# A change to a kernel

A Trainium2 kernel in Tile for eight cores. Each change is traced through the code before it is run; then its result is given, and at the end why.

## The inputs

From the reference program:

~~~python
kernel_name = 'mk_adaln_d1_jaxref_r8_a389e4'
~~~

The reference program's inputs, by name, type and shape, before any split over the cores:

~~~text
L0_attn_x: bfloat16 [16, 512, 128]
L0_attn_wq: bfloat16 [128, 128]
L0_attn_bq: bfloat16 [128]
L0_attn_wk: bfloat16 [128, 128]
L0_attn_bk: bfloat16 [128]
L0_attn_wv: bfloat16 [128, 128]
L0_attn_bv: bfloat16 [128]
L0_attn_wo: bfloat16 [128, 128]
L0_attn_bo: bfloat16 [128]
L0_ffn_gate_w: bfloat16 [8, 128]
L0_ffn_w1: bfloat16 [8, 128, 128]
L0_ffn_w2: bfloat16 [8, 128, 128]
L0_ffn_w3: bfloat16 [8, 128, 128]
L0_ffn_w1s: bfloat16 [1, 128, 128]
L0_ffn_w2s: bfloat16 [1, 128, 128]
L0_ffn_w3s: bfloat16 [1, 128, 128]
L0_c: bfloat16 [16, 128]
L0_wmod: bfloat16 [128, 768]
~~~

## The kernel

This version passes the check below.

~~~python
from contextlib import ExitStack
from concourse import bass_isa, mybir
import concourse.bass as bass
import concourse.tile as tile
from concourse.libnrt import ArmIdentity
from concourse.replica_groups import get_dma_mask_from_physical
F32 = mybir.dt.float32
BF16 = mybir.dt.bfloat16
ACTF = mybir.ActivationFunctionType
ALU = mybir.AluOpType
AX = mybir.AxisListType
ET = mybir.EngineType
PSUM = bass.MemoryType.PSUM
NB = 2
S = 512
D = 128
H = 16
NW = 8
PAD = 32
NE = 8
BIG = -1.0e30
L_HI, L_LO = 1.0e28, 1.0e-30
SHIFT = 40.0
EPS = 1e-5
SCALE = 8 ** -0.5
NC = 8
ARMS = 256
def _chip(k):
    a = ArmIdentity(k, n=ARMS)
    return [m for m in range(ARMS) if m // 128 == k // 128 and ArmIdentity(m, n=ARMS).pa.rid == a.pa.rid]
_ROUTES = {}
def _route(k, rank):
    if (k, rank) not in _ROUTES:
        src = ArmIdentity(k, n=ARMS).pa
        to = next(a.pa for a in (ArmIdentity(m, n=ARMS) for m in _chip(k)) if a.logical % NC == rank)
        _ROUTES[k, rank] = to, (get_dma_mask_from_physical(src.phys, to.phys) if src.phys != to.phys else 0)
    return _ROUTES[k, rank]
def input_shard_spec():
    c8 = ("core_a", "core_b", "hbm")
    return {"L0_attn_x": (c8, None, None), "L0_c": (c8, None)}
def kernel(tc, ins, outs):
    with ExitStack() as ctx:
        _body(ctx, tc, tc.nc, ins, outs[0])
def _body(ctx, tc, nc, ins, out):
    ent = ctx.enter_context
    cst = ent(tc.tile_pool(name="cst", bufs=1))
    wk = ent(tc.tile_pool(name="wk", bufs=2))
    sp = ent(tc.tile_pool(name="sp", bufs=2, space=PSUM))
    mp = ent(tc.tile_pool(name="mp", bufs=2, space=PSUM))
    pp = ent(tc.tile_pool(name="pp", bufs=2, space=PSUM))
    V, A, T, G = nc.vector, nc.scalar, nc.tensor, nc.gpsimd
    def ct(name, shape, dt=BF16):
        return cst.tile(shape, dt, name=name)
    x = ins["L0_attn_x"]
    xl0 = ct("xl0", [128, 4, D])
    xt = [ct(f"xt{b}", [128, 4, D]) for b in range(NB)]
    cc_ = ct("cc", [128, 2])
    cols = ct("cols", [128, 4])
    gwT = ct("gwT", [128, 8])
    wmod = ct("wmod", [128, 768])
    wsq = ct("wsq", [128, 4, 128])
    w1 = ct("w1", [128, NE + 1, 128])
    w2 = ct("w2", [128, NE + 1, 128])
    w3 = ct("w3", [128, NE + 1, 128])
    ident = ct("ident", [128, 128])
    sel = ct("sel", [128, 64])
    amask = ct("amask", [128, 3, 128])
    bmask = ct("bmask", [128, 8, 64])
    hmask = ct("hmask", [128, 8], F32)
    hmaskw = ct("hmaskw", [128, 8, 64])
    ones1 = ct("ones1", [1, 128])
    onesq = ct("onesq", [128, 128])
    zer = ct("zer", [128, 512])
    epst = ct("epst", [128, 1], F32)
    colf = ct("colf", [128, 4], F32)
    mod = ct("mod", [128, 6, 2], F32)
    gsc = ct("gsc", [128, 2, 2], F32)
    wT = ct("wT", [128, 4, 128])
    sc = ct("sc", [128, 2], F32)
    schi = ct("schi", [128, 2])
    sclo = ct("sclo", [128, 2])
    woG = [ct(f"woG{b}", [128, 128]) for b in range(NB)]
    w2G = [ct(f"w2G{b}", [128, NE + 1, 128]) for b in range(NB)]
    gbr = ct("gbr", [128, 2, 128])
    brow = [ct(f"brow{b}", [1, 128]) for b in range(NB)]
    hT = [ct(f"hT{b}", [128, S + 2 * PAD]) for b in range(NB)]
    kT = [ct(f"kT{b}", [128, S + 2 * PAD]) for b in range(NB)]
    q = [ct(f"q{b}", [128, S]) for b in range(NB)]
    qx = [ct(f"qx{b}", [128, NW, 8, 64]) for b in range(NB)]
    vt = [ct(f"vt{b}", [128, NW, 8, 18]) for b in range(NB)]
    onz = [ct(f"onz{i}", [128, 2, 8, 16]) for i in range(2)]
    rla = ct("rla", [128, NB, NW, 8], F32)
    oT = [ct(f"oT{b}", [128, S]) for b in range(NB)]
    y = [ct(f"y{b}", [128, 4, 128], F32) for b in range(NB)]
    h2T = [ct(f"h2T{b}", [128, 4, 128]) for b in range(NB)]
    gg = [ct(f"gg{b}", [128, 4, 2, 128]) for b in range(NB)]
    gT = [ct(f"gT{b}", [128, 2, 512]) for b in range(NB)]
    gbs = [ct(f"gbs{b}", [128, NE + 1, 512]) for b in range(NB)]
    xg = [ct(f"xg{b}", [128, NE + 1, 512]) for b in range(NB)]
    ob = [ct(f"ob{b}", [128, 4, 128]) for b in range(NB)]
    xh = {k: ct(f"xh{k}", [128, 4, 128]) for k in ("a0", "a1", "m0", "m1")}
    st = {k: ct(f"st{k}", [128, 4, 6], F32) for k in xh}
    mv = {k: ct(f"mv{k}", [128, 4, 2], F32) for k in xh}
    rs = {k: ct(f"rs{k}", [128, 4], F32) for k in xh}
    nm = {k: ct(f"nm{k}", [128, 4], F32) for k in xh}
    def dma(o, i):
        nc.sync.dma_start(out=o, in_=i)
    def loads():
        xa = x[0].rearrange("(j p) d -> p j d", p=128)
        dma(xl0[:, 0:2], xa[:, 0:2])
        dma(cc_[:], ins["L0_c"].rearrange("b d -> d b"))
        dma(wmod[:, 0:256], ins["L0_wmod"][:, 0:256])
        dma(xl0[:, 2:4], xa[:, 2:4])
        dma(wsq[:, 0, :], ins["L0_attn_wq"][:, :])
        dma(wsq[:, 1, :], ins["L0_attn_wk"][:, :])
        dma(cols[:, 0:1], ins["L0_attn_bq"].rearrange("(d o) -> d o", o=1))
        dma(cols[:, 1:2], ins["L0_attn_bk"].rearrange("(d o) -> d o", o=1))
        dma(wsq[:, 2, :], ins["L0_attn_wv"][:, :])
        dma(xt[1][:], x[1].rearrange("(p j) d -> p j d", j=4))
        dma(wmod[:, 256:768], ins["L0_wmod"][:, 256:768])
        dma(wsq[:, 3, :], ins["L0_attn_wo"][:, :])
        dma(cols[:, 2:3], ins["L0_attn_bv"].rearrange("(d o) -> d o", o=1))
        dma(cols[:, 3:4], ins["L0_attn_bo"].rearrange("(d o) -> d o", o=1))
        dma(xt[0][:], x[0].rearrange("(p j) d -> p j d", j=4))
        dma(gwT[:], ins["L0_ffn_gate_w"].rearrange("e d -> d e"))
        for t, n in ((w1, "w1"), (w3, "w3"), (w2, "w2")):
            dma(t[:, 0, :], ins["L0_ffn_" + n + "s"][0])
            dma(t[:, 1:9, :], ins["L0_ffn_" + n].rearrange("e d h -> d e h"))
    def consts1():
        V.memset(zer[:], 0.0)
        V.memset(epst[:], EPS)
        G.memset(ident[:], 0.0)
        G.affine_select(out=ident[:], in_=ident[:], pattern=[[-1, 128]], compare_op=ALU.not_equal,
                        fill=1.0, base=0, channel_multiplier=1)
        V.memset(ones1[:], 1.0)
        V.memset(onesq[:], 1.0)
        V.memset(amask[:, 1, :], SHIFT / SCALE / -BIG)
        V.tensor_tensor(sel[:], ident[:, 0:64], ident[:, 64:128], ALU.add)
        V.tensor_scalar(bmask[:], sel[:].unsqueeze(1).to_broadcast([128, 8, 64]), BIG, None, ALU.mult)
        for hb in (0, 64):
            am = amask[hb:hb + 64, 1, :]
            G.affine_select(out=am, in_=am, pattern=[[1, 128]], compare_op=ALU.is_ge,
                            fill=1.0, base=0, channel_multiplier=-1)
            G.affine_select(out=am, in_=am, pattern=[[-1, 128]], compare_op=ALU.is_ge,
                            fill=1.0, base=64, channel_multiplier=1)
        for t in (hT[0], kT[0]):
            G.memset(t[:, 0:PAD], 0.0)
            G.memset(t[:, PAD + S:], 0.0)
        G.tensor_copy(amask[:, 0, :], amask[:, 1, :])
        G.memset(amask[:, 0, 0:32], 1.0)
        G.tensor_copy(amask[:, 2, :], amask[:, 1, :])
        G.memset(amask[:, 2, 96:128], 1.0)
        for b in range(NB):
            G.memset(vt[b][:, :, :, 16:17], 1.0)
            V.memset(gg[b][:], 0.0)
        for t in onz:
            G.memset(t[:], 0.0)
        for t in (hT[1], kT[1]):
            G.memset(t[:, 0:PAD], 0.0)
            G.memset(t[:, PAD + S:], 0.0)
    def consts2():
        V.tensor_reduce(hmask[:], sel[:].rearrange("p (j d) -> p j d", d=8), AX.X, ALU.add)
        V.tensor_copy(hmaskw[:], hmask[:].unsqueeze(2).to_broadcast([128, 8, 64]))
    def bn(k, src, js):
        for j in js:
            V.bn_stats(st[k][:, j, :], src[:, j, :])
    def aggr(k, js):
        for j in js:
            V.bn_aggr(mv[k][:, j, :], st[k][:, j, :])
    def rstd(k, js):
        sl = slice(js[0], js[-1] + 1)
        A.activation(rs[k][:, sl], mv[k][:, sl, 1], ACTF.Ln, bias=epst[:])
        A.activation(rs[k][:, sl], rs[k][:, sl], ACTF.Exp, scale=-0.5)
    nwt = {}
    def newton(k):
        if k not in nwt:
            nwt[k] = [ct(f"{n}{k}", [128, 4], F32) for n in ("nu", "num", "ny", "nt")]
        u, um, yy, t = nwt[k]
        I32 = mybir.dt.int32
        out = [
            lambda: V.tensor_scalar(u[:], mv[k][:, :, 1], EPS, None, ALU.add),
            lambda: V.tensor_scalar(um[:], u[:], -0.5, None, ALU.mult),
            lambda: V.tensor_scalar(t[:].bitcast(I32), u[:].bitcast(I32), 1, None, ALU.logical_shift_right),
            lambda: V.tensor_scalar(yy[:].bitcast(I32), t[:].bitcast(I32), -1, 0x5f3759df, ALU.mult, ALU.add),
        ]
        for i in range(3):
            dst = rs[k] if i == 2 else yy
            out += [
                lambda: V.tensor_tensor(t[:], yy[:], yy[:], ALU.mult),
                lambda: V.tensor_tensor(t[:], t[:], um[:], ALU.mult),
                lambda dst=dst: V.scalar_tensor_tensor(dst[:], t[:], 1.5, yy[:], ALU.add, ALU.mult),
            ]
        return out
    def norm_v(k, src, js):
        for j in js:
            V.tensor_scalar(xh[k][:, j, :], src[:, j, :], mv[k][:, j, 0:1], rs[k][:, j:j + 1],
                            ALU.subtract, ALU.mult)
    def norm_g(k, src, js):
        sl = slice(js[0], js[-1] + 1)
        G.tensor_tensor(nm[k][:, sl], mv[k][:, sl, 0], rs[k][:, sl], ALU.mult)
        G.tensor_scalar(nm[k][:, sl], nm[k][:, sl], -1.0, None, ALU.mult)
        for j in js:
            G.tensor_scalar(xh[k][:, j, :], src[:, j, :], rs[k][:, j:j + 1], nm[k][:, j:j + 1],
                            ALU.mult, ALU.add)
    def xposes(k, js):
        ps = mp.tile([128, 4, 128], BF16, name="xhT", tag="m")
        for j in js:
            T.transpose(ps[:, j, :], xh[k][:, j, :], ident[:])
        return ps
    def silu_c1():
        A.activation(sc[:], cc_[:], ACTF.Exp, scale=-1.0)
        V.tensor_scalar(sc[:], sc[:], 1.0, None, ALU.add)
    def silu_c2():
        V.reciprocal(sc[:], sc[:])
    def silu_c3():
        V.tensor_tensor(schi[:], sc[:], cc_[:], ALU.mult)
    def silu_c4():
        V.tensor_tensor(sc[:], sc[:], cc_[:], ALU.mult)
    def silu_c5():
        V.tensor_tensor(sclo[:], sc[:], schi[:], ALU.subtract)
    mod2 = []
    fil = []
    def fill(n):
        if not fil:
            fil.append(pp.tile([128, 512], F32, name="fil", tag="po"))
        for _ in range(n):
            T.matmul(fil[0][:], lhsT=zer[:, 0:128], rhs=zer[:], start=True, stop=True)
    def mod_mm(blks, parts, pool, tag):
        ps = pool.tile([128, 6, 2], F32, name="mod_ps", tag=tag)
        for blk in blks:
            for k, s in enumerate(parts):
                T.matmul(ps[:, blk, :], lhsT=wmod[:, blk * 128:(blk + 1) * 128], rhs=s[:],
                         start=k == 0, stop=k == len(parts) - 1)
        return ps
    def qkv_half(h):
        cs = slice(PAD + 256 * h, PAD + 256 * h + 256)
        pq = mp.tile([128, 256], F32, name="pqh", tag="m")
        pk = mp.tile([128, 256], F32, name="pkh", tag="m")
        T.matmul(pk[:], lhsT=wT[:, 1, :], rhs=hT[0][:, cs], start=True, stop=True)
        T.matmul(pq[:], lhsT=wT[:, 0, :], rhs=hT[0][:, cs], start=True, stop=True)
        V.tensor_scalar(kT[0][:, cs], pk[:], colf[:, 1:2], None, ALU.add)
        A.activation(q[0][:, 256 * h:256 * h + 256], pq[:], ACTF.Identity, bias=colf[:, 0:1])
    def v_mm(b, w0, w1_):
        pv = mp.tile([128, 4, 8, 16], F32, name="pvp", tag="m")
        for w in range(w0, w1_):
            T.matmul(pv[:, w - w0], lhsT=hT[b][:, 64 * w:64 * w + 128], rhs=wT[:, 2, :], start=True, stop=True)
        return pv
    def qx_w(b, w, eng=V):
        eng.tensor_tensor(qx[b][:, w], q[b][:, 64 * w:64 * w + 64].unsqueeze(1).to_broadcast([128, 8, 64]),
                          hmaskw[:], ALU.mult)
    ptile, po_t = {}, {}
    def qk(g):
        b, w = divmod(g, NW)
        s = sp.tile([128, 2, 512], F32, name="s", tag="s")
        var = 0 if w == 0 else (2 if w == NW - 1 else 1)
        for gr in range(2):
            r = slice(64 * gr, 64 * gr + 64)
            T.matmul(s[:, gr, :], lhsT=kT[b][r, 64 * w:64 * w + 128], rhs=qx[b][r, w], start=True, stop=False)
        for gr in range(2):
            r = slice(64 * gr, 64 * gr + 64)
            T.matmul(s[:, gr, :], lhsT=amask[r, var, :], rhs=bmask[r], start=False, stop=True)
        return s
    def qk_exp(g):
        s = qk(g)
        p = wk.tile([128, 1024], BF16, name="p", tag="p", bufs=4)
        A.activation(p[:], s[:], ACTF.Exp, scale=SCALE)
        ptile[g] = p
    def slow_window(g):
        s = qk(g)
        sb = wk.tile([128, 1024], F32, name="slow_s", tag="slow_s", bufs=1)
        mx = wk.tile([128, 1024], F32, name="slow_m", tag="slow_m", bufs=1)
        V.tensor_copy(sb[:], s[:].rearrange("p g n -> p (g n)"))
        G.partition_all_reduce(mx[:], sb[:], 128, bass_isa.ReduceOp.max)
        V.tensor_tensor(sb[:], sb[:], mx[:], ALU.subtract)
        p = wk.tile([128, 1024], BF16, name="p", tag="p", bufs=4)
        A.activation(p[:], sb[:], ACTF.Exp, scale=SCALE)
        ptile[g] = p
    def pv(g):
        b, w = divmod(g, NW)
        if w % 2 == 0:
            po_t[g // 2] = pp.tile([128, 2, 8, 17], F32, name="po", tag="po")
        po = po_t[g // 2]
        for i in range(8):
            T.matmul(po[:, w % 2, i, :], lhsT=ptile[g][:, 128 * i:128 * i + 128], rhs=vt[b][:, w, i, 0:17],
                     start=True, stop=True)
    def onorm(pr):
        b, w2_ = divmod(pr, 4)
        po = po_t[pr]
        r_ = rla[:, b, 2 * w2_:2 * w2_ + 2, :]
        V.reciprocal(r_, po[:, :, :, 16])
        on = onz[pr % 2]
        for hh in range(2):
            r = slice(64 * hh, 64 * hh + 64)
            V.tensor_tensor(on[r, :, :, 8 * hh:8 * hh + 8], po[r, :, :, 8 * hh:8 * hh + 8],
                            r_[r].unsqueeze(3).to_broadcast([64, 2, 8, 8]), ALU.mult)
    def otr(pr):
        b, w2_ = divmod(pr, 4)
        pt = mp.tile([128, 2, 64], F32, name="pt", tag="m")
        for wi in range(2):
            T.matmul(pt[:, wi, :], lhsT=onz[pr % 2][:, wi], rhs=sel[:], start=True, stop=True)
        V.tensor_copy(oT[b][:, 128 * w2_:128 * w2_ + 128], pt[:])
    wog = ct("wog", [128, 2, 128])
    dg = ct("dg", [128, 2, 128])
    bg = ct("bg", [128, 2])
    ga_ = ct("gabs", [128, 2, 2], F32)
    def gates0():
        V.tensor_copy(mod[:, 2:6, :], mod2[0][:, 2:6, :])
        V.tensor_copy(colf[:, 2:4], cols[:, 2:4])
        G.tensor_scalar(mod[:, 4, :], mod[:, 4, :], 1.0, None, ALU.add)
        gv = mod[:].rearrange("p (a k) b -> p a k b", k=3)[:, :, 2, :]
        G.tensor_scalar(gsc[:], gv, 0.0, 2.0, ALU.is_ge, ALU.mult)
        G.tensor_scalar(gsc[:], gsc[:], -1.0, None, ALU.add)
        G.tensor_tensor(ga_[:], gv, gsc[:], ALU.mult)
        G.tensor_scalar(ga_[:], ga_[:], 0.25, None, ALU.max)
        G.tensor_tensor(gsc[:], gsc[:], ga_[:], ALU.mult)
        for b in range(NB):
            G.tensor_scalar(wog[:, b, :], wsq[:, 3, :], gsc[:, 0, b:b + 1], 0.0, ALU.mult, ALU.add)
        G.tensor_tensor(bg[:], gsc[:, 0, :], colf[:, 3:4].to_broadcast([128, 2]), ALU.mult)
    def gates_dg():
        for b in range(NB):
            G.tensor_scalar(dg[:, b, :], ident[:], gsc[:, 1, b:b + 1], 0.0, ALU.mult, ALU.add)
    def gates1():
        wps = mp.tile([128, 2, 128], BF16, name="wps", tag="m")
        for b in range(NB):
            T.transpose(wps[:, b, :], wog[:, b, :], ident[:])
        for b in range(NB):
            V.tensor_copy(woG[b][:], wps[:, b, :])
    def gates2():
        bps = mp.tile([1, 2, 128], F32, name="bps", tag="m")
        for b in range(NB):
            T.matmul(bps[:, b, :], lhsT=cols[:, 2:3], rhs=woG[b][:], start=True, stop=False)
            T.matmul(bps[:, b, :], lhsT=bg[:, b:b + 1], rhs=ident[:], start=False, stop=True)
        for b in range(NB):
            V.tensor_copy(brow[b][:], bps[:, b, :])
    def gates3():
        gps = mp.tile([128, 2, 128], F32, name="gps", tag="m")
        T.matmul(gps[:], lhsT=onesq[:], rhs=dg[:], start=True, stop=True)
        V.tensor_copy(gbr[:], gps[:])
    def w2g(b):
        G.tensor_tensor(w2G[b][:], w2[:], gbr[:, b, :].unsqueeze(1).to_broadcast([128, NE + 1, 128]), ALU.mult)
    def attn_out(b):
        py = mp.tile([128, 4, 128], F32, name="py", tag="m")
        oTv = oT[b][:].rearrange("d (p j) -> d j p", j=4)
        T.matmul(py[:], lhsT=ones1[:], rhs=brow[b][:].unsqueeze(1).to_broadcast([1, 4, 128]), start=True, stop=False,
                 skip_group_check=True)
        for j in range(4):
            T.matmul(py[:, j, :], lhsT=oTv[:, j, :], rhs=woG[b][:], start=False, stop=True, skip_group_check=True)
        V.tensor_tensor(y[b][:], py[:], xt[b][:], ALU.add)
    def h2(b, ps):
        A.activation(h2T[b][:], ps[:], ACTF.Identity, bias=mod[:, 3, b:b + 1], scale=mod[:, 4, b:b + 1])
    rt = {}
    for b in range(NB):
        rt[b] = [ct(f"{n}{b}", [128, 4, 8], F32) for n in ("lgs", "m8", "e", "se", "tanh")] + [ct(f"ss{b}", [128, 4], F32)]
    def route1(b):
        lg = mp.tile([128, 4, 8], F32, name="lg", tag="m")
        for j in range(4):
            T.matmul(lg[:, j, :], lhsT=h2T[b][:, j, :], rhs=gwT[:], start=True, stop=True)
        lgs, m8, e, se, t, ss = rt[b]
        V.tensor_copy(lgs[:], lg[:])
        for j in range(4):
            V.max(m8[:, j, :], lgs[:, j, :])
        V.tensor_tensor(e[:], lgs[:], m8[:, :, 0:1].to_broadcast([128, 4, 8]), ALU.subtract)
    def route2(b, tanh):
        lgs, m8, e, se, t, ss = rt[b]
        if not tanh:
            A.activation(e[:], e[:], ACTF.Exp)
        else:
            A.activation(t[:], e[:], ACTF.Tanh, scale=-0.5)
            V.tensor_scalar(e[:], t[:], -1.0, 1.0, ALU.mult, ALU.add)
            V.tensor_scalar(t[:], t[:], 1.0, None, ALU.add)
            V.reciprocal(t[:], t[:])
            V.tensor_tensor(e[:], e[:], t[:], ALU.mult)
        V.tensor_tensor(se[:], lgs[:], m8[:, :, 1:2].to_broadcast([128, 4, 8]), ALU.is_ge)
        V.tensor_reduce(ss[:], e[:], AX.X, ALU.add)
        V.tensor_tensor(se[:], se[:], e[:], ALU.mult)
        V.reciprocal(ss[:], ss[:])
        V.tensor_tensor(gg[b][:].rearrange("p j h (i c) -> p j h i c", c=32)[:, :, :, :, 0],
                        se[:].rearrange("p j (h i) -> p j h i", h=2),
                        ss[:].unsqueeze(2).unsqueeze(3).to_broadcast([128, 4, 2, 4]), ALU.mult)
    def gate_rows(b):
        gp = mp.tile([128, 2, 4, 128], BF16, name="gp", tag="m")
        for h in range(2):
            for j in range(4):
                T.transpose(gp[:, h, j, :], gg[b][:, j, h, :], ident[:])
        V.tensor_copy(gT[b][:], gp[:].rearrange("p h j d -> p h (j d)"))
    def gate_bc(b, e):
        h, i = divmod(e - 1, 4)
        G.partition_broadcast(gbs[b][:, e, :], gT[b][32 * i:32 * i + 1, h, :])
    def xg_sb(b, e):
        V.tensor_tensor(xg[b][:, e], h2T[b][:].rearrange("p j d -> p (j d)"), gbs[b][:, e], ALU.mult)
    def mk_xg(b, e):
        gb = mp.tile([128, 4, 128], BF16, name="gb", tag="m")
        for j in range(4):
            T.transpose(gb[:, j, :], gg[b][:, j, (e - 1) // 4, 32 * ((e - 1) % 4):32 * ((e - 1) % 4) + 1].to_broadcast([128, 128]), ident[:])
        V.tensor_tensor(xg[b][:, e].rearrange("p (j d) -> p j d", j=4), h2T[b][:], gb[:], ALU.mult)
    aps, sls, a3s = {}, {}, {}
    def up(u, evac):
        b, e = divmod(u, NE + 1)
        a = sp.tile([128, 2, 512], F32, name="a", tag="s")
        rhs = h2T[b][:].rearrange("p j d -> p (j d)") if e == 0 else xg[b][:, e]
        T.matmul(a[:, 0, :], lhsT=w1[:, e, :], rhs=rhs, start=True, stop=True)
        T.matmul(a[:, 1, :], lhsT=w3[:, e, :], rhs=rhs, start=True, stop=True)
        sl = wk.tile([128, 512], BF16, name="sl", tag="sl", bufs=3)
        A.activation(sl[:], a[:, 0, :], ACTF.Silu)
        a3 = a[:, 1, :]
        if evac:
            a3t = wk.tile([128, 512], BF16, name="a3", tag="a3", bufs=3)
            A.copy(a3t[:], a3)
            a3 = a3t[:]
        sls[u], a3s[u] = sl, a3
    acc = {}
    prs = {}
    def prod(u):
        if u not in prs:
            prs[u] = wk.tile([128, 512], BF16, name="pr", tag="pr", bufs=4)
        V.tensor_tensor(prs[u][:], a3s[u], sls[u][:], ALU.mult)
    def down(u):
        b, e = divmod(u, NE + 1)
        pr = prs[u]
        if e == 0 and b not in acc:
            acc[b] = pp.tile([128, 4, 128], F32, name="acc", tag="po")
        for j in range(4):
            T.matmul(acc[b][:, j, :], lhsT=pr[:, 128 * j:128 * j + 128], rhs=w2G[b][:, e, :],
                     start=(e == 0 and j == 0), stop=(e == NE), skip_group_check=True)
    def fin(b):
        V.tensor_tensor(ob[b][:], acc[b][:], y[b][:], ALU.add)
    every = [ct(f"every{b}", [128, NC, 512]) for b in range(NB)]
    ov = out.rearrange("(r b) (p j) d -> b p r (j d)", b=2, j=4)
    def send(cc, b):
        for arm in tc.SwitchCoreId([ET.Pool], n=ARMS):
            rank = arm.logical % NC
            if rank:
                to, mask = _route(int(arm), 0)
                cc.remote_dma(every[b][:, rank, :], ob[b][:].rearrange("p j d -> p (j d)"),
                              remote_sem=cc.sems[b], pid=to.pnc, routing_id=to.rid, dma_engine_mask=mask)
            else:
                if b == 0:
                    cc.wait_entry_barrier(synchronizes=[every[0][:], every[1][:]])
                total = sum(_route(k, 0)[1].bit_count() for k in _chip(int(arm)) if k != int(arm))
                cc.wait_inc(cc.sems[b], total, acquire=[every[b][:, 1:, :]])
        nc.sync.dma_start(out=ov[b][:, 0:1, :], in_=ob[b][:].rearrange("p (o j) d -> p o (j d)", o=1))
        nc.sync.dma_start(out=ov[b][:, 1:, :], in_=every[b][:, 1:, :])
    with tc.manual_schedule(engines={ET.PE, ET.Activation, ET.DVE, ET.Pool, ET.SP}):
        A.preload_act_table_set("natural_log_exp_and_others")
        loads()
        consts1()
        AJ, BJ = (0, 1), (2, 3)
        bn("a0", xl0, AJ)
        silu_c1()
        aggr("a0", AJ)
        silu_c2()
        rstd("a0", AJ)
        silu_c3()
        norm_v("a0", xl0, AJ)
        bn("a0", xl0, BJ)
        aggr("a0", BJ)
        fill(8)
        ps = mod_mm((0, 1), (schi,), mp, "m")
        V.tensor_scalar(mod[:, 1, :], ps[:, 1, :], 1.0, None, ALU.add)
        V.tensor_copy(mod[:, 0, :], ps[:, 0, :])
        xA = xposes("a0", AJ)
        wps = sp.tile([128, 4, 128], BF16, name="wT_ps", tag="s")
        for i in range(2):
            T.transpose(wps[:, i, :], wsq[:, i, :], ident[:])
        fill(4)
        rstd("a0", BJ)
        A.activation(hT[0][:, PAD:PAD + 256], xA[:, 0:2, :], ACTF.Identity, bias=mod[:, 0, 0:1], scale=mod[:, 1, 0:1])
        V.tensor_copy(wT[:, 0:2, :], wps[:, 0:2, :])
        V.tensor_copy(colf[:, 0:2], cols[:, 0:2])
        norm_v("a0", xl0, BJ)
        consts2()
        qkv_half(0)
        xB = xposes("a0", BJ)
        T.transpose(wps[:, 2, :], wsq[:, 2, :], ident[:])
        silu_c4()
        qx_w(0, 0)
        silu_c5()
        for j in range(4):
            V.bn_stats(st["a1"][:, j, :], xt[1][:, j, :])
        mod2.append(mod_mm((2, 3, 4, 5), (schi, sclo), pp, "po"))
        fill(4)
        A.activation(hT[0][:, PAD + 256:PAD + 512], xB[:, 2:4, :], ACTF.Identity, bias=mod[:, 0, 0:1], scale=mod[:, 1, 0:1])
        qk_exp(0)
        qx_w(0, 1)
        V.tensor_copy(wT[:, 2, :], wps[:, 2, :])
        gates0()
        aggr("a1", (0, 1, 2, 3))
        qkv_half(1)
        pva = v_mm(0, 0, 3)
        qk_exp(1)
        V.tensor_copy(vt[0][:, 0:3, :, 0:16], pva[:, 0:3])
        for w in range(4, 8):
            qx_w(0, w, G)
        gates_dg()
        for b in range(NB):
            G.memset(every[b][:].bitcast(F32), 0.0)
        qx_w(0, 3)
        pvb = v_mm(0, 3, 7)
        V.tensor_copy(vt[0][:, 3:7, :, 0:16], pvb[:])
        pvc = v_mm(0, 7, 8)
        V.tensor_copy(vt[0][:, 7, :, 0:16], pvc[:, 0])
        J4 = (0, 1, 2, 3)
        xs = {}
        def b1_hT():
            A.activation(hT[1][:, PAD:PAD + S].rearrange("d (p j) -> d j p", j=4), xs["a1"][:], ACTF.Identity,
                         bias=mod[:, 0, 1:2], scale=mod[:, 1, 1:2])
        def b1_q():
            pq = mp.tile([128, 512], F32, name="pq", tag="m")
            T.matmul(pq[:], lhsT=wT[:, 0, :], rhs=hT[1][:, PAD:PAD + S], start=True, stop=True)
            A.activation(q[1][:], pq[:], ACTF.Identity, bias=colf[:, 0:1])
        def b1_k():
            pk = mp.tile([128, 512], F32, name="pk", tag="m")
            T.matmul(pk[:], lhsT=wT[:, 1, :], rhs=hT[1][:, PAD:PAD + S], start=True, stop=True)
            V.tensor_scalar(kT[1][:, PAD:PAD + S], pk[:], colf[:, 1:2], None, ALU.add)
        def b1_v(i):
            pvx = v_mm(1, 4 * i, 4 * i + 4)
            A.copy(vt[1][:, 4 * i:4 * i + 4, :, 0:16], pvx[:])
        def xp(k):
            xs[k] = xposes(k, J4)
        def qx1():
            for w in range(2, 8):
                qx_w(1, w, G)
            qx_w(1, 0)
            qx_w(1, 1)
        def lnstat(k, src):
            bn(k, src, J4)
            aggr(k, J4)
        viol = ct("viol", [128, 4], F32)
        violb = ct("violb", [128, 1])
        flag = ct("flag", [1, 1], mybir.dt.int32)
        def guard_flag():
            V.tensor_reduce(viol[:, 0:1], rla[:], AX.XYZ, ALU.max)
            V.tensor_reduce(viol[:, 1:2], rla[:], AX.XYZ, ALU.min)
            V.tensor_scalar(viol[:, 2:3], viol[:, 0:1], L_HI, None, ALU.is_gt)
            V.scalar_tensor_tensor(violb[:], viol[:, 1:2], L_LO, viol[:, 2:3], ALU.is_lt, ALU.add)
            fp = mp.tile([1, 1], F32, name="fp", tag="m")
            T.matmul(fp[:], lhsT=violb[:], rhs=onesq[:, 0:1], start=True, stop=True)
            V.tensor_copy(flag[:], fp[:])
        mid = {
            0: [lambda: qx_w(0, 2)],
            6: [lambda: rstd("m0", J4), lambda: norm_v("m0", y[0], J4)],
            7: [lambda: h2(0, xs["m0"])],
        }
        extra = {
            0: [lambda: rstd("a1", J4), lambda: norm_v("a1", xt[1], J4)],
            1: [lambda: xp("a1"), b1_hT, gates1],
            2: [b1_q, b1_k, qx1, gates2],
            3: [lambda: b1_v(0), lambda: b1_v(1), gates3, lambda: w2g(0), lambda: w2g(1)],
            5: [lambda: attn_out(0), lambda: lnstat("m0", y[0])],
            6: [lambda: xp("m0")],
            7: [lambda: route1(0), lambda: route2(0, False)],
        }
        for i in range(9):
            if 0 < i < 8:
                qk_exp(2 * i)
            for f in mid.get(i, []):
                f()
            if i >= 2:
                otr(i - 2)
            if 0 < i < 8:
                qk_exp(2 * i + 1)
            if i >= 1:
                pv(2 * i - 2)
                pv(2 * i - 1)
                onorm(i - 1)
            for f in extra.get(i, []):
                f()
        cc = ctx.enter_context(tc.collective(replica_groups=[list(range(NC))],
                                             shared_outs=[every[0][:], every[1][:]], sems=2))
        NU = 2 * (NE + 1)
        EV = lambda u: u < 9 or u % 3 == 1
        def early_experts():
            up(0, EV(0))
            mk_xg(0, 1)
            prod(0)
            up(1, EV(1))
            mk_xg(0, 2)
        guard_flag()
        early_experts()
        otr(7)
        gate_rows(0)
        attn_out(1)
        prod(1)
        down(0)
        for e in range(3, 9):
            gate_bc(0, e)
        bad = nc.values_load(flag[0:1, 0:1], engines=[ET.PE, ET.Activation, ET.DVE, ET.Pool], min_val=0, max_val=512)
        with tc.If(bad > 0, preferred_fallthrough_block=False):
            for g in range(16):
                slow_window(g)
                pv(g)
                if g % 2:
                    onorm(g // 2)
                    otr(g // 2)
            attn_out(0)
            attn_out(1)
            lnstat("m0", y[0])
            for f in newton("m0"):
                f()
            norm_v("m0", y[0], J4)
            xp("m0")
            h2(0, xs["m0"])
            route1(0)
            route2(0, True)
            early_experts()
            gate_rows(0)
            prod(1)
            down(0)
            for e in range(3, 9):
                gate_bc(0, e)
        nt = newton("m1")
        lnstat("m1", y[1])
        work = {
            1: nt[0:7],
            2: nt[7:] + [lambda: norm_v("m1", y[1], J4)],
            3: [lambda: xp("m1")],
            4: [lambda: h2(1, xs["m1"]), lambda: route1(1)],
            5: [lambda: route2(1, True), lambda: gate_rows(1)] + [lambda e=e: gate_bc(1, e) for e in range(3, 9)],
        }
        xg_sb(0, 3)
        for u in range(1, NU + 1):
            if u + 1 < NU:
                up(u + 1, EV(u + 1))
            if u < NU:
                n = u + 3
                if n < NU and n % 9 != 0:
                    (mk_xg if n % 9 < 3 else xg_sb)(*divmod(n, 9))
                if u > 1:
                    prod(u)
            for f in work.get(u, []):
                f()
            if u > 1:
                down(u - 1)
            if u - 1 == 8:
                fin(0)
                send(cc, 0)
        fin(1)
        send(cc, 1)
~~~

## The check

Each version is built for the chip and then run in the instruction-level simulator with its race detector on. The run must end, and the outputs must be finite and agree with the reference within bounds. A version can fail by a data race, a semaphore race, a deadlock, NaN or inf, wrong values, a read of memory that it has not written, or a refusal by the build. The simulator fills memory that was never written with NaN and refuses most reads of bytes that still belong to an earlier tile. Tile gives a tile its slot at its first write; tiles of one tag take their slots in the order in which the code first writes them, while other ready work may be reordered; a deadlock over slots is found when the kernel is built.

## Change 1, to the kernel above

~~~diff
--- before.py
+++ after.py
@@ -46,8 +46,8 @@
     cst = ent(tc.tile_pool(name="cst", bufs=1))
     wk = ent(tc.tile_pool(name="wk", bufs=2))
     sp = ent(tc.tile_pool(name="sp", bufs=2, space=PSUM))
-    mp = ent(tc.tile_pool(name="mp", bufs=2, space=PSUM))
-    pp = ent(tc.tile_pool(name="pp", bufs=2, space=PSUM))
+    mp = ent(tc.tile_pool(name="mp", bufs=3, space=PSUM))
+    pp = ent(tc.tile_pool(name="pp", bufs=1, space=PSUM))
     V, A, T, G = nc.vector, nc.scalar, nc.tensor, nc.gpsimd
     def ct(name, shape, dt=BF16):
         return cst.tile(shape, dt, name=name)
@@ -219,12 +219,10 @@
     def silu_c5():
         V.tensor_tensor(sclo[:], sc[:], schi[:], ALU.subtract)
     mod2 = []
-    fil = []
     def fill(n):
-        if not fil:
-            fil.append(pp.tile([128, 512], F32, name="fil", tag="po"))
+        f = mp.tile([128, 512], F32, name="fil", tag="m")
         for _ in range(n):
-            T.matmul(fil[0][:], lhsT=zer[:, 0:128], rhs=zer[:], start=True, stop=True)
+            T.matmul(f[:], lhsT=zer[:, 0:128], rhs=zer[:], start=True, stop=True)
     def mod_mm(blks, parts, pool, tag):
         ps = pool.tile([128, 6, 2], F32, name="mod_ps", tag=tag)
         for blk in blks:
@@ -418,7 +416,8 @@
         b, e = divmod(u, NE + 1)
         pr = prs[u]
         if e == 0 and b not in acc:
-            acc[b] = pp.tile([128, 4, 128], F32, name="acc", tag="po")
+            acc[b] = (pp.tile([128, 4, 128], F32, name="acc", tag="po") if b == 0 else
+                      mp.tile([128, 4, 128], F32, name="acc", tag="m"))
         for j in range(4):
             T.matmul(acc[b][:, j, :], lhsT=pr[:, 128 * j:128 * j + 128], rhs=w2G[b][:, e, :],
                      start=(e == 0 and j == 0), stop=(e == NE), skip_group_check=True)
@@ -440,7 +439,7 @@
                 cc.wait_inc(cc.sems[b], total, acquire=[every[b][:, 1:, :]])
         nc.sync.dma_start(out=ov[b][:, 0:1, :], in_=ob[b][:].rearrange("p (o j) d -> p o (j d)", o=1))
         nc.sync.dma_start(out=ov[b][:, 1:, :], in_=every[b][:, 1:, :])
-    with tc.manual_schedule(engines={ET.PE, ET.Activation, ET.DVE, ET.Pool, ET.SP}):
+    with tc.manual_schedule(engines={ET.PE, ET.Activation, ET.Pool, ET.SP}):
         A.preload_act_table_set("natural_log_exp_and_others")
         loads()
         consts1()
@@ -477,7 +476,7 @@
         silu_c5()
         for j in range(4):
             V.bn_stats(st["a1"][:, j, :], xt[1][:, j, :])
-        mod2.append(mod_mm((2, 3, 4, 5), (schi, sclo), pp, "po"))
+        mod2.append(mod_mm((2, 3, 4, 5), (schi, sclo), mp, "m"))
         fill(4)
         A.activation(hT[0][:, PAD + 256:PAD + 512], xB[:, 2:4, :], ACTF.Identity, bias=mod[:, 0, 0:1], scale=mod[:, 1, 0:1])
         qk_exp(0)
@@ -548,7 +547,8 @@
             3: [lambda: b1_v(0), lambda: b1_v(1), gates3, lambda: w2g(0), lambda: w2g(1)],
             5: [lambda: attn_out(0), lambda: lnstat("m0", y[0])],
             6: [lambda: xp("m0")],
-            7: [lambda: route1(0), lambda: route2(0, False)],
+            7: [lambda: route1(0)],
+            8: [lambda: onorm(7), lambda: route2(0, False)],
         }
         for i in range(9):
             if 0 < i < 8:
@@ -562,7 +562,8 @@
             if i >= 1:
                 pv(2 * i - 2)
                 pv(2 * i - 1)
-                onorm(i - 1)
+                if i < 8:
+                    onorm(i - 1)
             for f in extra.get(i, []):
                 f()
         cc = ctx.enter_context(tc.collective(replica_groups=[list(range(NC))],
@@ -581,9 +582,7 @@
         gate_rows(0)
         attn_out(1)
         prod(1)
-        down(0)
-        for e in range(3, 9):
-            gate_bc(0, e)
+        fill(6)
         bad = nc.values_load(flag[0:1, 0:1], engines=[ET.PE, ET.Activation, ET.DVE, ET.Pool], min_val=0, max_val=512)
         with tc.If(bad > 0, preferred_fallthrough_block=False):
             for g in range(16):
@@ -605,9 +604,9 @@
             early_experts()
             gate_rows(0)
             prod(1)
-            down(0)
-            for e in range(3, 9):
-                gate_bc(0, e)
+        down(0)
+        for e in range(3, 9):
+            gate_bc(0, e)
         nt = newton("m1")
         lnstat("m1", y[1])
         work = {
~~~

### Trace

1. The hunks, in order.
   - Pools: `mp` goes from 2 to 3 bufs and `pp` from 2 to 1.
   - `fill`: a fresh `fil` tile per call in `mp` tag `m`; it was one tile in `pp` tag `po`.
   - `down`: `acc[0]` stays in `po`; `acc[1]` goes to `m`.
   - `manual_schedule`: `ET.DVE` leaves the set, so Vector order becomes the scheduler's.
   - `mod2`: its PSUM tile moves from `po` to `m`.
   - `extra`: `route2(0, False)` moves from trip 7 to trip 8, preceded by `onorm(7)`; the loop calls `onorm(i - 1)` only for `i < 8`.
   - Before the `If`: `down(0)` and six `gate_bc` go; `fill(6)` comes.
   - Inside the `If`: the same `down(0)` and `gate_bc` leave the block and run once after it.

2. PSUM space. `sp` tag `s` holds `[128, 2, 512]` F32, which is 4096 bytes or 2 banks, times 2 bufs, so 4 banks. Largest `m` tile: `[128, 512]` F32, or `[128, 4, 128]` F32, 2048 bytes, 1 bank; 3 bufs give 3. `po` is `2*8*17*4 = 1088` bytes, padded to 1 bank, 1 buf. The sum is 4 + 3 + 1 = 8, all the banks there are. It fits.

3. Can `po` with one slot stall? The tiles of the tag, by first write, are now `po_t[0]` … `po_t[7]`, the slow-path ones, then `acc[0]`. Trip i=1: `pv(0)`, `pv(1)` write `po_t[0]`, `onorm(0)` reads it. Trip 2: `pv(2)` needs the slot, held until `onorm(0)` ends; that needs only `po_t[0]`, `rla` and `onz[0]`, nothing issued later on PE. Trip 5: `pv(8)` waits for `onorm(3)`, which writes `onz[1]` after `otr(1)`, issued on trip 3. Trip 8: `otr(6)`, `pv(14)`, `pv(15)`, then `extra[8]` runs `onorm(7)`, whose `onz[1]` was read by `otr(5)` on trip 7. No consumer waits on a later PE instruction.

4. Is `onorm(7)` lost? The loop skips it at i=8, and `8: [lambda: onorm(7), ...]` in the same trip calls it. `guard_flag()` reads all of `rla` and `otr(7)` reads `onz[1]`, both later. Every window's reciprocal is therefore written before the reduction.

5. Does the later `route2(0, False)` miss a reader? It writes `gg[0]`; the first readers are `mk_xg(0, 1)` in `early_experts()` and `gate_rows(0)`, both after the loop. `route1(0)` on trip 7 wrote `e`, `lgs`, `m8`. The Exp lands on ACT after `qk_exp(15)`. Order of definition and use holds.

6. Slow path and the single `po` slot. In the `If`, `pv(0)` allocates `po`, `pv(1)` fills the other half, `onorm(0)` and `otr(0)` run at g=1, then g=2 allocates again. If `acc[0]` were still allocated before the `If` it would hold the only slot through this loop. It is not: the first `down(0)` stands after the block, when `onorm(7)` of the slow path has read its tile. The move of `down(0)` fits the one-slot pool.

7. What does the moved `down(0)` read? `prs[0]`, `w2G[0]`. `prod(0)` in the first `early_experts()` creates `prs[0]`; in the slow path `if u not in prs` is false and the same tile is rewritten. So both paths leave data under one name, and it is read after the join. `prs[1]` is treated likewise, read by `down(1)` at u=2. `pr` has 4 bufs: `prs[0]`, `prs[1]`, then `prs[2]` at u=2 and `prs[3]` at u=3; `prs[4]` waits for `down(0)`, already past.

8. The moved `gate_bc(0, e)` for e=3..8 read `gT[0]`, written by `gate_rows(0)` before the `If` and again within it, and write `gbs[0]`. `xg_sb(0, 3)` follows. No `gbs` read is left ahead of its write.

9. `m` in the prologue, 3 slots. First writes: f(8), `mod_ps`, `xA`, f(4), `pk`, `pq`, `xB`, `mod2`, f(4), `pk1`, `pq1`, `pva`, `pvb`, `pvc`. Suspicion: `xB`, `mod2` and the third fill occupy all three, so could `pk1` starve? The fill has no reader and releases when its matmuls end. `xB` is read by the ACT line writing `hT[0]` 288:544, printed before `qk_exp(0)`. `mod2` is read by `V.tensor_copy(mod[:, 2:6, :], mod2[0][:, 2:6, :])` in `gates0`, printed before `qkv_half(1)`, and depends on PE only through `mod2`. `pq1` and `pva` then follow their predecessors' DVE or ACT copies. No circle.

10. `m` later. `xs["a1"]` is consumed by `b1_hT` at once. `xs["m0"]` lives from trip 6 to `h2` in trip 7's `mid`, with only `s` tiles between on PE. `xs["m1"]` lives from u=3 to u=4. `acc[1]` is first written by `down(9)` at u=10. The last other `m` tiles are `mk_xg` for n=10 and 11 at u=7 and 8, and `gate_rows(1)` at u=5; none follows. So `acc[1]` holding a slot until `fin(1)` blocks nobody. `fill(6)` takes one slot after `attn_out(1)` and releases it unread.

11. Accumulation bits. The Trainium skill's PSUM page says a `first_mm` matmul clears the bits of its whole bank over the quadrants written. `acc[1]` starts only at e=0, j=0 and owns a full bank, so j=1..3 overwrite and later e add. `mod_mm` closes each two-column group before the next start, so its finished data survive the clearing. `fill` writes its own tile with `start=True, stop=True`.

12. `zer` for the added fills: `V.memset(zer[:], 0.0)` is the sole write. With DVE unpinned it may be placed elsewhere, but `fill(8)` reads `zer` and carries that dependency. No NaN source.

13. DVE unpinned: which order was only implicit? DVE hazards run through tiles: `sc` from `silu_c3` to `silu_c5`, the `t`/`yy` chain in `newton` with `bitcast` views of the same tiles, `onz` between `onorm` and `otr`, `prs`, `flag` before `values_load`. All are tracked reads and writes. The Vector page warns that its DRAIN does not make a same-engine read-after-write safe and a semaphore is needed; Tile generates those for recorded dependencies. No DVE code here keeps flop state across instructions or uses a raw semaphore.

14. Could free DVE order combine with pinned PE, ACT and Pool into a slot deadlock? The tags DVE writes first are `pr` and `slow_s`; tiles of one tag keep code order, and `prod(u)` needs only `down(u-4)`. All PSUM tiles are first written by PE in pinned order, and steps 3, 9 and 10 show the consumers they trace in `po` and `m` depending on earlier code only. The original code order is thus likely a valid completion.

15. The `If` and `send`. The `If` is scheduled as one unit, and DVE is still in the `engines` list of `values_load`. `fin(b)` writes `ob[b]`, which `remote_dma` on Pool reads; the arms are on Pool, still pinned. Entry barrier, `wait_inc` totals and `every` memsets are untouched. After `send(cc, 0)` no Pool compute is queued that another engine would need, so the root's wait holds up only Pool.

16. Weighing. No fault is found. The riskiest places are the single `po` slot across the conditional block, closed by the `down(0)` after the `If`, and the unpinned Vector queue, closed by tracked tile dependencies. The remaining doubt is the builder's treatment of a partly pinned schedule around the `If`, which the printed lines do not show. The forecast is a pass.

Verdict before the run: it passes the check (chance of passing: 82 in 100).

### Result

The version passed the check.

## Why change 1 passed

A near version deadlocked:

~~~text
concourse.bass_interp.DeadlockException: Deadlock detected!
Tile po_907 (needed by I-908, InstMatmult from kernel.py::282) is waiting for a slot of tag 'po' (without tag= or offset=, a tile's tag is its name) of pool 'pp' (bufs=1); all of that tag's slots are held by acc_869.
If the tiles on a line above must be live at the same time, raise bufs= for their tag or give some of them another tag.
Core 0, ins I-909, InstMatmult from kernel.py::282 deadlocked waiting for instruction I-908, InstMatmult from kernel.py::282 to start in instruction I-909
[cut]
~~~

From that version to this one:

~~~diff
--- before.py
+++ after.py
@@ -583,5 +583,4 @@
         attn_out(1)
         prod(1)
-        down(0)
         fill(6)
         bad = nc.values_load(flag[0:1, 0:1], engines=[ET.PE, ET.Activation, ET.DVE, ET.Pool], min_val=0, max_val=512)
@@ -606,5 +605,5 @@
             gate_rows(0)
             prod(1)
-            down(0)
+        down(0)
         for e in range(3, 9):
             gate_bc(0, e)
~~~

The easiest place to break is the single `po` slot of `pp` (`bufs=1`) across the conditional block. `down(0)` allocates `acc[0]` in that tag, and the tile lives until `fin(0)`, after the `If`. Inside the `If`, `slow_window(g)` is followed by `pv(g)`, which allocates a `po` tile at each even g.

This version keeps it right by calling `down(0)` once, dedented to stand after the block. By then `onorm(7)`, in the main loop or the slow path, has read the last `po` tile, so the slot is free for `acc[0]`.

The near version called `down(0)` before `fill(6)` and again inside the `If`. Its message says `po_907` is "waiting for a slot of tag 'po'" and that all slots "are held by acc_869". Only `pv` makes a `po` tile, and after `acc[0]` exists `pv` stands only in the slow path. That wait could never end, because the release of `acc[0]` comes after the block.

The starting kernel had the same early `down(0)`; `bufs=2` protected it, leaving `po` a second slot.

The deciding rule is that a live tile keeps its slot until its last access, read or write. The message shows it, and the printed order applies it.

On a chip. No chip run of this version is shown, and a pass in the simulator leaves that open.

The trace in hindsight. Step 6 decided it: it named the fault of the near version, an `acc[0]` allocated before the `If`, and closed it with the moved `down(0)`. Step 9's count of `m` tiles and step 10's lifetimes recount correctly.

Step 15 is false in "the root's wait holds up only Pool": `cc.wait_inc` in its default form executes nothing and holds no engine; here later reads and writes of `every[b][:, 1:, :]` wait for the count.

Step 14's "The tags DVE writes first are `pr` and `slow_s`" omits `cst` tags such as `zer`, each a lone tile without slot contention.

Step 13's "All are tracked" and step 16's doubt about a partly pinned schedule rested on unprinted builder behaviour; the pass shows no fault from either, and in the simulator only.

To carry over. When a pool tag is cut to one slot, list every tile of that tag in code order, conditional bodies included, and check that each one's last access, read or write, comes before the next one's first write. A tile allocated before an `If` whose last reader has to run after it holds its slot through the whole block.
